# A change to a kernel

A Trainium2 kernel in raw Bass. Each change is traced through the code before it is run; then its result is given, and at the end why.

## The inputs

The reference program's inputs, by name, type and shape:

~~~text
L0_attn_x: float32 [2, 1024, 128]
L0_attn_Wq: float32 [128, 128]
L0_attn_Wk: float32 [128, 32]
L0_attn_Wv: float32 [128, 32]
L0_attn_Wo: float32 [128, 128]
L0_ffn_w_freq_real: float32 [128, 128]
L0_ffn_w_freq_imag: float32 [128, 128]
L0_ffn_bias: float32 [128]
L1_attn_W_qkv: float32 [128, 384]
L1_attn_W_out: float32 [128, 128]
L1_ffn_sim_matrix: float32 [128, 16]
L1_ffn_gates: float32 [16]
L1_ffn_q_proj: float32 [16, 128, 128]
L1_ffn_k_proj: float32 [16, 128, 128]
L1_ffn_v_proj: float32 [16, 128, 128]
L1_ffn_o_proj: float32 [16, 128, 128]
~~~

## The kernel

This version passes the check below. Parts that the changes do not touch are left out, as marked.

~~~python
from contextlib import ExitStack
import numpy as np
import concourse.bass as bass
from concourse import mybir
F32 = mybir.dt.float32
BF16 = mybir.dt.bfloat16
F32R = mybir.dt.float32r
ALU = mybir.AluOpType
ACT = mybir.ActivationFunctionType
AX_X = mybir.AxisListType.X
P = 128
D = 128
NB, S = 2, 1024
NT = NB * S // P
QUAD = 4
NQ = NT // QUAD
QN = QUAD * P
H, DH = 16, 8
G, HG = 4, 4
# ... lines 20 to 27 stand in the diff
K_MAX0 = N_BIAS + ROWS0
K_EXP0 = K_MAX0 + 2
STRIP = 32
NH = NB * H
NU = NH * KB
OW = S // 4
# ... lines 34 to 48 stand in the diff
def build(nc, x, wq, wk, wv, wo, w_re, w_im, bias, w_qkv, w_out, sim, gates, p_q, p_k, p_v, p_o,
          ident, c_cos, c_sin, c_nsin, slopes, kpos, rank, out):
    scale = float(DH) ** -0.5
# ... lines 52 to 59 stand in the diff
        def sem(name):
            return ctx.enter_context(nc.semaphore(name))
        ident_sb = sb("ident_sb", [P, P])
        ones = sb("ones", [P, P])
# ... lines 64 to 71 left out
        sim_sb, sim_n = sb("sim_sb", [P, E]), sb("sim_n", [P, E])
        gate_sb = sb("gate_sb", [P, E])
        share, bias_r = sb("share", [P, P], F32R), sb("bias_r", [P, D], F32R)
        rank_sb = sb("rank_sb", [P, E])
        half = sb("half", [P, NT])
        phalf = sb("phalf", [P, NT])
        xa = sb("xa", [P, NT, D])
# ... lines 79 to 88 stand in the diff
        rec0 = sb("rec0", [P, 2, H, 4])
        st = sb("st", [P, NQ, QUAD, 6])
# ... lines 91 to 95 left out
        def bank(n, count=1):
            return psum[n // 4][:, n % 4 * QN:(n % 4 + count) * QN]
        rt = [sb(f"rt{n}", [P, NT, E]) for n in range(6)]
# ... lines 99 to 102 left out
        k0 = sb("k0", [P, K_RING * S], F32R, first_attention)
# ... lines 104 to 106 left out
        mx_all = sb("mx_all", [P, 2, KB], F32, first_attention)
        mx_parts = sb("mx_parts", [P, 2, 2 * KB], F32R, first_attention)
# ... lines 109 to 118 stand in the diff
        attentions.close()
        k_stage = xb[:].rearrange("p t d -> p (t d)")[:, 0:S]
        slope_stage = xb[:].rearrange("p t d -> p (t d)")[:, S:S + H]
        w_hi = sb("w_hi", [P, E * (W3 + D)], F32R)
        w_lo = sb("w_lo", [P, E * (W3 + D)], F32R)
# ... lines 124 to 144 left out
        ld_c, ld_w1, ld_bias, ld_we = (sem(n) for n in ("ld_c", "ld_w1", "ld_bias", "ld_we"))
        w1_scaled, bias_step, bias_set = sem("w1_scaled"), sem("bias_step"), sem("bias_set")
        const_set = sem("const_set")
# ... lines 148 to 151 left out
        xT_ps = [sem(f"xT_ps{n}") for n in range(2)]
# ... lines 153 to 162 stand in the diff
        first_in, first_rest_in = sem("first_in"), sem("first_rest_in")
        reps_in = [sem(f"reps_in{n}") for n in range(K_RING)]
        max0_ps, max0_done, mx_all_set = sem("max0_ps"), sem("max0_done"), sem("mx_all_set")
        mx_hi_set, mx_parts_set, mx_T_ps = sem("mx_hi_set"), sem("mx_parts_set"), sem("mx_T_ps")
        mrow0_set = sem("mrow0_set")
        mrow0_in = [sem(f"mrow0_in{n}") for n in range(2)]
# ... lines 169 to 179 stand in the diff
        ln_var = [sem(f"ln_var{n}") for n in range(3)]
        ln_std = [sem(f"ln_std{n}") for n in range(3)]
# ... lines 182 to 189 stand in the diff
        lg_ps, gate_exp, nrm_root = sem("lg_ps"), sem("gate_exp"), sem("nrm_root")
# ... lines 191 to 195 left out
        w_hi_set, w_lo_set, op_hi_set = sem("w_hi_set"), sem("w_lo_set"), sem("op_hi_set")
# ... lines 197 to 204 left out
        z_ps, w_set, fin_var, fin_std, fin_set = (
# ... lines 206 to 213 stand in the diff
            return bank(4 * b + (2 if f or part else 0), 2)
        def flip_bank(q):
            return bank(2 * q)
# ... lines 217 to 222 left out
        def weight_piece(ap, i):
            n, e = i // 4, i % 4 * WE
            if n == 3:
                return ap[:, E * W3 + e * D:E * W3 + (e + WE) * D].rearrange("p (e n) -> p e n", e=WE)
            return ap[:, 0:E * W3].rearrange("p (e n) -> p e n", e=E)[:, e:e + WE, n * D:(n + 1) * D]
# ... lines 228 to 238 stand in the diff
            xv = x.rearrange("b (t p) d -> p (b t) d", p=P)
            for q in range(NQ):
                sp.dma_start(xa[:, q * QUAD:(q + 1) * QUAD, :], xv[:, q * QUAD:(q + 1) * QUAD, :]).then_inc(ld_x[q], 16)
                if q == 0:
                    sp.dma_start(ident_sb[:], ident).then_inc(ld_c, 16)
                    sp.dma_start(w_qkv0[:, 0, :], wq).then_inc(ld_c, 16)
                    sp.dma_start(w_qkv0[:, 1, :].rearrange("p (r n) -> p r n", r=HG),
                                 wk.unsqueeze(1).broadcast_to([P, HG, G * DH])).then_inc(ld_c, 16)
                    sp.dma_start(w_qkv0[:, 2, 0:G * DH], wv).then_inc(ld_c, 16)
# ... lines 248 to 250 left out
            for dst, src in ((cos_sb, c_cos), (sin_sb, c_sin), (nsin_sb, c_nsin), (wre_sb, w_re), (wim_sb, w_im)):
                sp.dma_start(dst[:], src).then_inc(ld_dft, 16)
            def store_q0(q):
# ... lines 254 to 264 stand in the diff
                    r0 = STRIP * (strip + a) + N_BIAS
                    sp.dma_start(q0[r0:r0 + ROWS0, g * HG * QN:(g + 1) * HG * QN].bitcast(F32),
                                 dq0[:, :, b, a, g * HG:(g + 1) * HG].rearrange("i d h n -> (i d) (h n)")
                                 ).then_inc(landed[c % K_RING], 16)
                    sp.dma_start(k0[r0:r0 + ROWS0, (c % K_RING) * S:(c % K_RING + 1) * S].bitcast(F32),
                                 dk0[:, :, c, :].rearrange("i d n -> (i d) n")).then_inc(landed[c % K_RING], 16)
            def load_first():
                for a in range(2):
                    r0 = STRIP * a + N_BIAS
# ... lines 274 to 277 left out
                for a in range(2):
                    r0 = STRIP * a + N_BIAS
# ... lines 280 to 286 left out
            def store_max(j):
                h = j % H
                sp.wait_ge(mrow0_set, j + 1)
                for a in range(2):
                    row = STRIP * (2 + a) + K_MAX0
                    dst = q0[row:row + 2, h * QN:(h + 1) * QN].bitcast(F32)
# ... lines 293 to 323 stand in the diff
            sp.wait_ge(rows_set, 2)
# ... lines 325 to 331 left out
            for dst, src in ((wo_sb, wo), (w_qkv1, w_qkv), (wout_sb, w_out), (sim_sb, sim), (rank_sb, rank)):
                sp.dma_start(dst[:], src).then_inc(ld_w1, 16)
            sp.dma_start(bias_sb[:], bias.unsqueeze(0).broadcast_to([P, D])).then_inc(ld_bias, 16)
            sp.dma_start(gate_sb[:], gates.unsqueeze(0).broadcast_to([P, E])).then_inc(ld_bias, 16)
            stored0(1)
            def load_piece(i):
                p, e = (p_q, p_k, p_v, p_o)[i // 4], i % 4 * WE
                sp.dma_start(weight_piece(big, i), p[e:e + WE].rearrange("e c h -> c e h")).then_inc(ld_we, 16)
            for j in range(NH):
                store_max(j)
                c = j // HG + 1
                if j % HG == 0 and K_RING <= c < NS:
                    sp.wait_ge(s0_ps, HG * KB * (c - K_RING + 1))
                    load_scores(c)
                c = (j + 2) // HG + 1
# ... lines 347 to 377 stand in the diff
                    at = sp.snap(q * QUAD)
                    sp.wait_ge(fin_set, q + 3)
                    sp.dma_start(out_t[:, bass.ds(at, QUAD), :], y_out[:, u]).then_inc(stored[u], 16)
# ... lines 381 to 383 left out
        def _(pool):
            steps = [0]
            def fill(ap, value):
                pool.memset(ap, value).then_inc(const_set, 1)
                steps[0] += 1
                pool.wait_ge(const_set, steps[0])
# ... lines 390 to 395 left out
            pool.tensor_copy(k0[:].rearrange("p (r n) -> p r n", n=S),
                             k_stage.unsqueeze(1).broadcast_to([P, K_RING, S])).then_inc(rows_set, 1)
            def store_k0(q):
                b, c0 = q // 2, (q % 2) * QN
# ... lines 400 to 413 stand in the diff
            for q in range(2):
                store_k0(q)
            pool.tensor_copy(q0[:, HG * QN:].rearrange("p (h n) -> p h n", n=QN),
                             slope_stage[:, HG:].unsqueeze(2).broadcast_to([P, H - HG, QN])).then_inc(rest_set, 1)
# ... lines 418 to 435 left out
            def second_parts(first, last):
                for n in range(first, last):
                    at = slice(n * WC, (n + 1) * WC)
                    pool.wait_ge(w_hi_set, n + 1)
                    pool.tensor_tensor(w_lo[:, at], big[:, at], w_hi[:, at].bitcast(F32), ALU.subtract).then_inc(
                        w_lo_set, 1)
            for j in range(NH):
# ... lines 443 to 445 left out
                parts = mx_parts[:, j % 2, :].rearrange("p (a o i) -> p o a i", a=2, o=2)
                top = mx_all[:, j % 2, :].rearrange("p (a i) -> p a i", a=2)
                pool.tensor_scalar(parts[:, 0], top, -1.0, None, ALU.mult).then_inc(mx_hi_set, 1)
                pool.wait_ge(mx_hi_set, j + 1)
# ... lines 450 to 476 stand in the diff
            second_parts(NWC // 2, 3 * NWC // 4)
            for b in range(NB):
                tiles = slice(b * KB, (b + 1) * KB)
                pool.wait_ge(nrm_ss[b], NQ // NB)
                pool.tensor_tensor(r1[0][:, tiles], r1[0][:, tiles], phalf[:, tiles], ALU.pow).then_inc(nrm_root, 1)
            second_parts(3 * NWC // 4, NWC)
            def op_second(t, a, u):
                pool.tensor_tensor(op_lo[:, a, u, :], xT[:, bass.ds(t * P, P)], op_hi[:, a, u, :].bitcast(F32),
                                   ALU.subtract).then_inc(xc_set, 1)
# ... lines 486 to 491 left out
            def k_second(t):
                pool.wait_ge(kq_sb, t + 4 + 1)
                pool.sem_inc(pool_step, 1)
                at = bass.ds(t * P, P)
# ... lines 496 to 567 left out
        def _(pe):
# ... lines 569 to 708 left out
            def qkv_products(q):
# ... lines 710 to 717 left out
                for t in range(QUAD):
                    for odd in range(2):
                        mm = pe.matmul(values[KSEG * odd:KSEG * (odd + 1), t * KSEG:(t + 1) * KSEG],
# ... lines 721 to 726 left out
            for n in range(-AHEAD, NU + 2):
# ... lines 728 to 750 left out
                elif k == 12:
# ... lines 752 to 757 stand in the diff
            ffn_products(1)
# ... lines 759 to 764 stand in the diff
            qkv_products(1)
            att_T(3)
# ... lines 767 to 787 stand in the diff
                    mm.then_inc(at_ps[1], 1)
                for q in range(NQ):
# ... lines 790 to 875 stand in the diff
                tiles_T(xb, q, bank(q)).then_inc(x3T_ps, 1)
            pe.wait_ge(sim_ready, 1)
            for t in range(NT):
                if t % KB == 0:
                    pe.wait_ge(x3T_sb, 2 * (t // KB) + 2)
                mm = pe.matmul(bank(7)[:, t * E:(t + 1) * E], xT[:, t * P:(t + 1) * P], sim_n[:], start=True, stop=True)
            mm.then_inc(lg_ps, 1)
            pe.wait_ge(w_lo_set, NWC)
# ... lines 884 to 888 left out
            def to_channels(pair, a):
                pe.wait_ge(tok_set, 2 * pair + 2)
                pe.wait_ge(kq_sb, 2 * pair + 2)
                for u in range(2):
                    for n in range(2):
                        mm = pe.transpose(bank(4 + a)[:, (2 * u + n) * P:(2 * u + n + 1) * P],
# ... lines 895 to 915 left out
            def scores(t, u):
                pe.wait_ge(q_set, t + 1)
                pe.wait_ge(p_set, t + 1)
                for i in range(2):
                    at = bass.ds(t // KB * S + i * QN, QN)
# ... lines 921 to 985 left out
        def _(act):
            def copy(dst, src):
                return act.activation(dst, src, ACT.Copy)
# ... lines 989 to 1032 left out
            def normalise(n, q, dst):
                act.wait_ge(ln_nb[n], q + 1)
                for t in range(QUAD):
                    ins = act.activation(dst[:, tile(q, t), :], res_bank(n, q)[:, t * D:(t + 1) * D], ACT.Identity,
                                         bias=nb[:, q, t:t + 1], scale=rstd[:, q, t:t + 1])
                ins.then_inc(ln_out[n], 1)
# ... lines 1039 to 1042 left out
            def x2_copy(q):
                act.wait_ge(xT_ps[1], q + 1)
                copy(xT[:, q * QN:(q + 1) * QN], flip_bank(q))
                if q >= 2:
                    act.wait_ge(qk_ps[1], q - 1)
                copy(xs[:, q % 2, :].rearrange("p (r two i) -> p r two i", two=2, i=16),
# ... lines 1049 to 1094 stand in the diff
                attT_copy(q, bank(q), at_ps[1], at_sb[1])
            def x3_copy(q):
                act.wait_ge(x3T_ps, q + 1)
                copy(xT[:].rearrange("p (t n) -> p t n", n=P)[:, tiles(q), :],
# ... lines 1099 to 1227 left out
        def _(dve):
            steps = [0]
            def link(ins):
                steps[0] += 1
                ins.then_inc(dve_step, 1)
                dve.wait_ge(dve_step, steps[0])
            dve.wait_ge(ld_c, 4 * 16)
            dve.tensor_scalar(w_qkv0[:, 0, :], w_qkv0[:, 0, :], scale, None, ALU.mult).then_inc(wq_scaled, 1)
            dve.wait_ge(ld_rows, 2 * 16)
            dve.tensor_copy(q0[:, 0:HG * QN].rearrange("p (h n) -> p h n", n=QN),
                            slope_stage[:, 0:HG].unsqueeze(2).broadcast_to([P, HG, QN])).then_inc(rows_set, 1)
            for q in range(NQ):
                dve.wait_ge(hi_set, q + 1)
                if q >= 2:
# ... lines 1242 to 1263 stand in the diff
                dve.wait_ge(max0_done, (j + 1) * KB)
                dve.reduce_max(mx_all[:, j % 2, :].rearrange("p (a i) -> p a i", a=2), mx2[:, j % 2], AX_X).then_inc(
                    mx_all_set, 1)
            for m in range(NU):
                j, i, kh = m // KB, m % KB // 2, m % 2
                dve.wait_ge(max0_ps, m + 1)
                dve.reduce_max(mx2[:, j % 2, :, i, kh], bank(2 * (m % 2), 2).rearrange("p (a n) -> p a n", a=2),
                               AX_X).then_inc(max0_done, 1)
                if m % KB == KB - 1:
                    head_max(j)
            def stats(n, q, ready):
                dve.wait_ge(ready, q + 1)
                for t in range(QUAD):
                    ins = dve.bn_stats(st[:, q, t, :], res_bank(n, q)[:, t * D:(t + 1) * D])
                link(ins)
                for t in range(QUAD):
                    ins = dve.bn_aggr(mv[:, q, t, :], st[:, q, t, :])
                link(ins)
                dve.tensor_scalar(ve[:, q, :], mv[:, q, :, 1], EPS, None, ALU.add).then_inc(ln_var[n], 1)
            def shift(n, q):
                dve.wait_ge(ln_std[n], q + 1)
                dve.scalar_tensor_tensor(out=nb[:, q, :], in0=mv[:, q, :, 0], scalar=-1.0, in1=rstd[:, q, :],
                                         op0=ALU.mult, op1=ALU.mult).then_inc(ln_nb[n], 1)
            def heads0(q, part):
                b, f = q // 2, q % 2
                at = slice(8 * part, 8 * part + 8)
                dve.wait_ge(ot0_ps, 2 * q + part + 1)
                o = half_banks(b, f, part).rearrange("p (h r c) -> p h r c", r=4, c=32)
                if b:
                    dve.wait_ge(ot0_read, 2 * f + part + 1)
                link(dve.reciprocal(rec0[:, f, at], o[:, :, :, DH]))
                dve.tensor_tensor(xT[:, q * QN:(q + 1) * QN].rearrange("p (r h d) -> p h r d", r=4, h=H)[:, at],
                                  o[:, :, :, 0:DH], rec0[:, f, at].unsqueeze(3).broadcast_to([P, 8, 4, DH]),
                                  ALU.mult).then_inc(ot0_read, 1)
# ... lines 1298 to 1303 left out
            def x2_copy(q):
                dve.wait_ge(xT_ps[1], q + 1)
                dve.tensor_copy(xT[:, q * QN:(q + 1) * QN], flip_bank(q))
                dve.tensor_copy(xs[:, q % 2, :].rearrange("p (r two i) -> p r two i", two=2, i=16),
                                kept(flip_bank(q), QN // 64)).then_inc(xT_sb[1], 1)
            def normalise(n, q, dst):
                dve.wait_ge(ln_nb[n], q + 1)
                for t in range(QUAD):
                    ins = dve.tensor_scalar(dst[:, tile(q, t), :], res_bank(n, q)[:, t * D:(t + 1) * D],
                                            rstd[:, q, t:t + 1], nb[:, q, t:t + 1], ALU.mult, ALU.add)
                ins.then_inc(ln_out[n], 1)
# ... lines 1315 to 1324 left out
            heads0(1, 1)
            ft_copy(0)
            at_copy(1)
            stats(1, 0, fm_ps)
            stats(0, 1, wo_ps[0])
# ... lines 1330 to 1375 stand in the diff
                link(dve.reciprocal(gate_sb[:], gate_sb[:]))
            def sim_scale():
                dve.wait_ge(sim_root_done, 1)
                link(dve.tensor_scalar(sim_n[:], sim_n[:], 1e-12, None, ALU.max))
# ... lines 1380 to 1410 stand in the diff
                shift(2, q - 1)
            shift(2, NQ - 1)
            for q in range(NQ - 1):
                xq, sq = xb[:, tiles(q), :], xa[:, tiles(q), :]
                dve.wait_ge(ln_out[2], q + 1)
                link(dve.tensor_tensor(sq, xq, xq, ALU.mult))
                dve.reduce_sum(r1[0][:, tiles(q)], sq, AX_X).then_inc(nrm_ss[q // 2], 1)
# ... lines 1418 to 1587 left out
~~~

## The check

Each version is built for the chip and then run in the instruction-level simulator with its race detector on. The run must end, and the outputs must be finite and agree with the reference within bounds. A version can fail by a data race, a semaphore race, a deadlock, NaN or inf, wrong values, a read of memory that it has not written, or a refusal by the build. The simulator fills memory that was never written with NaN and refuses most reads of bytes that still belong to an earlier tile.

## Change 1, to the kernel above

~~~diff
--- before.py
+++ after.py
@@ -20,8 +20,6 @@
 NS = NB * G
 KB = S // P
 SEG, KSEG = 128, 64
-PARTS = 3
-ROWS = PARTS * PARTS * DH
 N_BIAS = 2
 PAIRS = 3
 ROWS0 = PAIRS * DH
@@ -34,15 +32,12 @@
 P_RING = 8
 K_RING = 2
 AHEAD = 14
-MAX_ROW = ROWS
-K_MAX = ROWS
-K_EXP = ROWS + 2
-RING = 4
-STEPS = KB * HG
+HALF = 64
+NK = QN // 2
+M_RING = 2
 E = 16
 EPS = 1e-5
 W3 = 3 * D
-K_STORES = (1, PARTS)
 WC, NWC = 1024, 8
 WE, PIECES = 4, 16
 YR = 4
@@ -52,8 +47,6 @@
     scale_moe = float(D) ** -0.5
     dq0 = nc.dram_tensor("q_parts_0", [PAIRS, DH, NB, 2, H, QN], F32).ap()
     dk0 = nc.dram_tensor("k_parts_0", [PAIRS, DH, NS, S], F32).ap()
-    dq1 = nc.dram_tensor("q_parts_1", [PARTS * DH, NH, S], BF16).ap()
-    dk1 = nc.dram_tensor("k_parts_1", [PARTS * DH, NH, S // 2], BF16).ap()
     with ExitStack() as ctx:
         def sb(name, shape, dt=F32, over=ctx):
             return over.enter_context(nc.sbuf_tensor(name, shape, dt))
@@ -79,10 +72,13 @@
         xb = sb("xb", [P, NT, D])
         xT = sb("xT", [P, NT * P])
         probs = sb("probs", [P, 2, HG * S])
-        o_seg = probs[:, 1, :]
+        p_seg = probs[:, 0, 0:2 * S].rearrange("p (u n) -> p u n", u=2)
+        pT_seg = probs[:, 0, 2 * S:4 * S].rearrange("p (u n) -> p u n", u=2)
+        qk = probs[:, 1, 0:NQ * (QN + NK)].rearrange("p (q n) -> p q n", q=NQ)
+        k_heads = probs[:, 1, NQ * (QN + NK):].rearrange("p (u n) -> p u n", u=M_RING)
         probs0 = probs[:].rearrange("p a (u n) -> p (a u) n", n=S)
-        mx = sb("mx", [P, STEPS])
-        mrow = sb("mrow", [STEPS, 2, P], BF16)
+        mx = sb("mx", [P, 2, H])
+        row_sums, strip = sb("row_sums", [P, H]), sb("strip", [P, 8])
         attT = sb("attT", [P, 2, QN])
         xs = sb("xs", [P, 2, QN // 2])
         rec = sb("rec", [P, 2, H])
@@ -109,10 +105,7 @@
         mrow0 = sb("mrow0", [2 * KB, 2, P], F32R, first_attention)
         first_attention.close()
         attentions = ExitStack()
-        q_rep = sb("q_rep", [P, RING * HG * S], BF16, attentions)
-        k_rep1 = sb("k_rep1", [P, RING * HG * S // 2], BF16, attentions)
-        qk_r = sb("qk_r", [P, 2 * QN], F32, attentions)
-        qk_p = sb("qk_p", [P, 2, PARTS, 2 * QN], BF16, attentions)
+        sb("weight_space", [P, 2 * E * (W3 + D)], F32, attentions)
         v_blk = sb("v_blk", [P, NT * 8 * 32], F32, attentions)
         v_all = v_blk[:, 0:NS * KB * 32]
         big = sb("big", [P, NS * S], F32, attentions)
@@ -153,10 +146,9 @@
         xT_sb = [sem(f"xT_sb{n}") for n in range(2)]
         qk_ps = [sem(f"qk_ps{n}") for n in range(2)]
         hi_set, lo_set = sem("hi_set"), sem("lo_set")
-        part_set = [sem("part1_hi"), sem("part1_mid"), sem("qk_split1")]
-        qk_split = part_set[2]
-        q_out = [[sem(f"q_out{n}_{odd}") for odd in range(2)] for n in range(2)]
-        k_out = [[sem(f"k_out{n}_{odd}") for odd in range(2)] for n in range(2)]
+        strip_set, qk_set, k_heads_set = sem("strip_set"), sem("qk_set"), sem("k_heads_set")
+        q_out = [sem(f"q_out{odd}") for odd in range(2)]
+        k_out = [sem(f"k_out{odd}") for odd in range(2)]
         v_ps = [sem(f"v_ps{n}") for n in range(2)]
         v_sb = [sem(f"v_sb{n}") for n in range(2)]
         repm_in = [sem(f"repm_in{n}") for n in range(K_RING)]
@@ -169,11 +161,9 @@
         s0_ps, s0_free, p0_free, o0_free = (
             sem(n) for n in ("s0_ps", "s0_free", "p0_free", "o0_free"))
         ot0_ps, ot0_read = sem("ot0_ps"), sem("ot0_read")
-        seg_max_ps, seg_max_done, seg_max_all = sem("seg_max_ps"), sem("seg_max_done"), sem("seg_max_all")
-        mrow_set, mrow_in = sem("mrow_set"), sem("mrow_in")
-        seg_s_ps, seg_s_free, seg_p_free, seg_o_free = (
-            sem(n) for n in ("seg_s_ps", "seg_s_free", "seg_p_free", "seg_o_free"))
-        ot_ps, ot_read = sem("ot_ps"), sem("ot_read")
+        seg_ps, seg_max_done, seg_less, seg_exp = sem("seg_ps"), sem("seg_max_done"), sem("seg_less"), sem("seg_exp")
+        seg_pT_ps, seg_pT_sb, seg_out_ps = sem("seg_pT_ps"), sem("seg_pT_sb"), sem("seg_out_ps")
+        ot_read = sem("ot_read")
         at_ps = [sem(f"at_ps{n}") for n in range(2)]
         at_sb = [sem(f"at_sb{n}") for n in range(2)]
         wo_ps = [sem(f"wo_ps{n}") for n in range(2)]
@@ -182,8 +172,6 @@
         ln_nb = [sem(f"ln_nb{n}") for n in range(3)]
         ln_out = [sem(f"ln_out{n}") for n in range(3)]
         ft_ps, ft_sb, fm_ps = sem("ft_ps"), sem("ft_sb"), sem("fm_ps")
-        qk_read = sem("qk_read")
-        rep1_in = [sem(f"rep1_in{n}") for n in range(RING)]
         x3T_ps, x3T_sb = sem("x3T_ps"), sem("x3T_sb")
         sim_sq, sim_ss, sim_root, sim_root_done, sim_ready = (
             sem(n) for n in ("sim_sq", "sim_ss", "sim_root", "sim_root_done", "sim_ready"))
@@ -206,8 +194,6 @@
             sem(n) for n in ("z_ps", "w_set", "fin_var", "fin_std", "fin_set"))
         stored = [sem(f"stored{n}") for n in range(2)]
         out_t = out.rearrange("b (t p) d -> p (b t) d", p=P)
-        words = mybir.dt.uint32
-        two_ones = 0x3F803F80
         def o_bank():
             return bank(7)
         def half_banks(b, f, part):
@@ -228,11 +214,12 @@
         def kept(ap, units):
             return bass.AP(ap.tensor, ap.offset, [list(ap.ap[0]), [2 * 32, units], [32 + 1, 2], [2, 16]])
         def parts0_stored(engine, q):
-            engine.wait_ge(q_out[0][q % 2], q // 2 * PAIRS * 16)
-            engine.wait_ge(k_out[0][q % 2], q // 2 * PAIRS * 16)
-        def parts1_stored(engine, q):
-            engine.wait_ge(q_out[1][q % 2], q // 2 * PARTS * 16)
-            engine.wait_ge(k_out[1][q % 2], q // 2 * PARTS * 16)
+            engine.wait_ge(q_out[q % 2], q // 2 * PAIRS * 16)
+            engine.wait_ge(k_out[q % 2], q // 2 * PAIRS * 16)
+        def seg_bank(t, n, count=1):
+            return bank((4 if t >= 6 and t % 2 else 0) + n, count)
+        def before(t):
+            return t - 1 if t <= 6 else t - 2
         block = ctx.enter_context(nc.Block())
         @block.sync
         def _(sp):
@@ -254,11 +241,11 @@
                 for i, (part, ready) in enumerate(((qk_hi, hi_set), (qk_hi, hi_set), (qk_lo, lo_set))):
                     sp.wait_ge(ready, q + 1)
                     sp.dma_start(dq0[i, :, q // 2, q % 2].rearrange("d h n -> h d n"),
-                                 part[:, q % 2, 0:QN].bitcast(F32)).then_inc(q_out[0][q % 2], 16)
+                                 part[:, q % 2, 0:QN].bitcast(F32)).then_inc(q_out[q % 2], 16)
             def stored0(b):
                 for odd in range(2):
-                    sp.wait_ge(q_out[0][odd], (b + 1) * PAIRS * 16)
-                    sp.wait_ge(k_out[0][odd], (b + 1) * PAIRS * 16)
+                    sp.wait_ge(q_out[odd], (b + 1) * PAIRS * 16)
+                    sp.wait_ge(k_out[odd], (b + 1) * PAIRS * 16)
             def load_group(c, strip, landed):
                 b, g = c // G, c % G
                 for a in range(2):
@@ -293,31 +280,6 @@
                     sp.dma_start(dst.rearrange("o (r n) -> o r n", n=P),
                                  mrow0[KB * a:KB * (a + 1), j % 2, :].bitcast(F32)
                                  ).then_inc(mrow0_in[j % 2], 16)
-            def store_q1(q):
-                b, c0 = q // 2, (q % 2) * QN
-                for i in range(PARTS):
-                    sp.wait_ge(part_set[i], q + 1)
-                    sp.dma_start(dq1[i * DH:(i + 1) * DH, b * H:(b + 1) * H, c0:c0 + QN].rearrange("d h n -> h d n"),
-                                 qk_p[:, q % 2, i, 0:QN]).then_inc(q_out[1][q % 2], 16)
-            def stored1(b):
-                for odd in range(2):
-                    sp.wait_ge(q_out[1][odd], (b + 1) * PARTS * 16)
-                    sp.wait_ge(k_out[1][odd], (b + 1) * PARTS * 16)
-            def load_rep(s):
-                slot, n = s % RING, S * HG // 2
-                sp.dma_start(q_rep[0:ROWS, slot * HG * S:(slot + 1) * HG * S],
-                             dq1[:, s * HG:(s + 1) * HG].rearrange("r h n -> r (h n)").unsqueeze(1).broadcast_to(
-                                 [PARTS * DH, PARTS, HG * S])).then_inc(rep1_in[slot], 16)
-                part = dk1[:, s * HG:(s + 1) * HG].rearrange("(j d) h n -> d j (h n)", j=PARTS)
-                for i in range(PARTS):
-                    r0 = i * PARTS * DH
-                    sp.dma_start(k_rep1[r0:r0 + PARTS * DH, slot * n:(slot + 1) * n], part).then_inc(rep1_in[slot], 16)
-            def load_mrow(s):
-                at = (s % RING) * (HG * S)
-                sp.wait_ge(mrow_set, s + 1)
-                for part in range(2):
-                    dst = q_rep[MAX_ROW + part:MAX_ROW + part + 1, at:at + HG * S]
-                    sp.dma_start(dst.rearrange("o (r n) -> o r n", n=P), mrow[:, part, :]).then_inc(mrow_in, 16)
             for q in range(2):
                 store_q0(q)
             stored0(0)
@@ -347,31 +309,9 @@
                 if j % HG == 2 and K_RING <= c < NS:
                     sp.wait_ge(max0_ps, HG * KB * (c - K_RING + 1))
                     load_maxima(c)
-            for q in range(2):
-                store_q1(q)
-            sp.wait_ge(const_set, 9)
-            sp.wait_ge(s0_ps, NU)
-            stored1(0)
-            for s in range(2):
-                load_rep(s)
-            for s in range(2, RING):
-                load_rep(s)
-            for q in range(2, NQ):
-                store_q1(q)
-            load_mrow(0)
-            load_mrow(1)
             sp.wait_ge(ot0_ps, 2 * NQ)
-            for i in range(RING):
+            for i in range(PIECES):
                 load_piece(i)
-            stored1(1)
-            for s in range(NS - RING):
-                sp.wait_ge(seg_s_ps, 2 * (s + 1))
-                load_rep(s + RING)
-                load_mrow(s + 2)
-                for i in range(3):
-                    load_piece(RING + 3 * s + i)
-            for s in range(NS - RING + 2, NS):
-                load_mrow(s)
             with sp.Fori(0, NQ // 2) as i:
                 for u in range(2):
                     q = 2 * i + u
@@ -400,14 +340,7 @@
                 for j, (part, ready) in enumerate(((qk_hi, hi_set), (qk_lo, lo_set), (qk_hi, hi_set))):
                     pool.wait_ge(ready, q + 1)
                     pool.dma_start(dk0[j, :, b * G:(b + 1) * G, c0:c0 + QN].rearrange("d g n -> g d n"),
-                                   part[0:G * DH, q % 2, QN:2 * QN].bitcast(F32)).then_inc(k_out[0][q % 2], 16)
-            def store_k1(q):
-                b, n = q // 2, QN // 2
-                c0 = (q % 2) * n
-                for j in range(PARTS):
-                    pool.wait_ge(part_set[j], q + 1)
-                    pool.dma_start(dk1[j * DH:(j + 1) * DH, b * H:(b + 1) * H, c0:c0 + n].rearrange("d h n -> h d n"),
-                                   qk_p[:, q % 2, j, QN:QN + n]).then_inc(k_out[1][q % 2], 16)
+                                   part[0:G * DH, q % 2, QN:2 * QN].bitcast(F32)).then_inc(k_out[q % 2], 16)
             def root(n, q):
                 pool.wait_ge(ln_var[n], q + 1)
                 pool.tensor_tensor(rstd[:, q, :], ve[:, q, :], half[:, 0:QUAD], ALU.pow).then_inc(ln_std[n], 1)
@@ -450,27 +383,35 @@
                 pool.tensor_tensor(parts[:, 1], top, parts[:, 0].bitcast(F32), ALU.add).then_inc(mx_parts_set, 1)
                 if j == 2:
                     layer1_constants()
+            def head_keys(t):
+                q, at = t // QUAD, QN + t % QUAD * KSEG
+                if t == 0:
+                    pool.wait_ge(strip_set, 1)
+                pool.wait_ge(qk_set, q + 1)
+                if t >= M_RING:
+                    pool.wait_ge(seg_ps, t - M_RING + 1)
+                pool.tensor_tensor(k_heads[:, t % M_RING, :].rearrange("p (h k) -> p h k", h=8),
+                                   qk[:, q, at:at + KSEG].unsqueeze(1).broadcast_to([P, 8, KSEG]),
+                                   strip[:].unsqueeze(2).broadcast_to([P, 8, KSEG]), ALU.mult).then_inc(k_heads_set, 1)
             root(0, 0)
             root(1, 0)
             root(0, 1)
             pool.wait_ge(ln_std[0], 2)
-            pool.wait_ge(s0_ps, NU)
-            pool.wait_ge(max0_done, NU)
-            fill(k_rep1[64:96, :].bitcast(words), two_ones)
-            root(1, 1)
-            store_k1(0)
-            root(0, 2)
-            pool.wait_ge(ln_std[0], 3)
             pool.wait_ge(p0_free, NU)
             blocks(0, NS * KB)
-            store_k1(1)
+            head_keys(0)
+            root(1, 1)
+            head_keys(1)
+            root(0, 2)
             root(0, 3)
             root(1, 2)
+            head_keys(2)
             root(1, 3)
-            store_k1(2)
-            store_k1(3)
-            pool.wait_ge(sim_root, 1)
-            pool.tensor_tensor(sim_n[:], sim_n[:], phalf[:, 0:E], ALU.pow).then_inc(sim_root_done, 1)
+            for t in range(3, NT):
+                head_keys(t)
+                if t == 5:
+                    pool.wait_ge(sim_root, 1)
+                    pool.tensor_tensor(sim_n[:], sim_n[:], phalf[:, 0:E], ALU.pow).then_inc(sim_root_done, 1)
             second_parts(0, NWC // 2)
             for q in range(NQ):
                 root(2, q)
@@ -752,6 +693,40 @@
                     wo_products(1)
                 elif k == 15:
                     x2_T(0)
+            def seg_scores(t):
+                q, at = t // QUAD, t % QUAD * P
+                pe.wait_ge(k_heads_set, t + 1)
+                pe.wait_ge(v_sb[1], q + 1)
+                if t == 7:
+                    pe.wait_ge(sim_root, 1)
+                if t:
+                    pe.wait_ge(seg_less, before(t) + 1)
+                for half in range(2):
+                    rows = slice(HALF * half, HALF * half + HALF)
+                    mm = pe.matmul(seg_bank(t, half), qk[rows, q, at:at + P], k_heads[rows, t % M_RING, :],
+                                   start=True, stop=True)
+                mm.then_inc(seg_ps, 1)
+            def seg_T(t, half):
+                pe.wait_ge(seg_exp, t + 1)
+                pe.wait_ge(qk_set, NQ if t >= 7 else 2)
+                pe.wait_ge(v_sb[1], NQ if t >= 7 else 2)
+                if half or t:
+                    pe.wait_ge(seg_pT_sb, 2 * t + 1 if half else 2 * before(t) + 2)
+                for n in range(QUAD):
+                    at = (QUAD * half + n) * P
+                    mm = pe.transpose(seg_bank(t, 2)[:, n * P:(n + 1) * P], p_seg[:, t % 2, at:at + P], ident_sb[:])
+                mm.then_inc(seg_pT_ps, 1)
+            def seg_out(t):
+                pe.wait_ge(seg_pT_sb, 2 * t + 2)
+                if t:
+                    pe.wait_ge(ot_read, before(t) + 1)
+                for pair in range(8):
+                    mm = pe.matmul(seg_bank(t, 3)[:, pair * 32:(pair + 1) * 32], pT_seg[:, t % 2, pair * P:(pair + 1) * P],
+                                   vblk(t, pair), start=True, stop=True)
+                mm.then_inc(seg_out_ps, 1)
+            def vblk(g, pair):
+                at = ((g + KB) % NT * 8 + pair) * 32
+                return v_blk[:, at:at + 32]
             qkv_products(0)
             ffn_T(1)
             heads_T(1, 0, 0, 8)
@@ -759,6 +734,7 @@
             heads_T(1, 0, 8, 16)
             att_T(2)
             wo_products(2)
+            seg_scores(0)
             heads_T(1, 1, 0, 8)
             x2_T(1)
             heads_T(1, 1, 8, 16)
@@ -767,21 +743,39 @@
             ffn_T(2)
             wo_products(3)
             ffn_products(2)
+            seg_T(0, 0)
+            seg_scores(1)
+            seg_T(0, 1)
             ffn_T(3)
             x2_T(2)
+            seg_out(0)
             ffn_products(3)
+            seg_T(1, 0)
+            seg_scores(2)
+            seg_T(1, 1)
             qkv_products(2)
+            seg_out(1)
             x2_T(3)
+            seg_T(2, 0)
+            seg_scores(3)
+            seg_T(2, 1)
+            seg_out(2)
             qkv_products(3)
-            def heads_tile(t, source):
-                if t >= 8:
-                    pe.wait_ge(ot_read, t - 7)
-                for g in range(G):
-                    mm = pe.transpose(bank(t % 8)[:, g * P:(g + 1) * P], source(t, g), ident_sb[:])
-                mm.then_inc(ot_ps, 1)
+            pe.wait_ge(sim_sq, 1)
+            pe.wait_ge(qk_set, 3)
+            pe.matmul(flip_bank(2)[:, 0:E], ones[:], rt[0][:, 0, :], start=True, stop=True).then_inc(sim_ss, 1)
+            for t in range(3, NT):
+                ahead = t + 1 if t < 6 else t + 2
+                seg_T(t, 0)
+                if ahead < NT:
+                    seg_scores(ahead)
+                seg_T(t, 1)
+                seg_out(t)
+                if t == 5:
+                    seg_scores(7)
             def project(w):
                 for q in range(NQ):
-                    pe.wait_ge(ot_read, min(NT, max(4 * q + 4, 9 + q)))
+                    pe.wait_ge(ot_read, NT)
                     for t in range(QUAD):
                         mm = pe.transpose(bank(q)[:, t * P:(t + 1) * P], xT[:, (q * QUAD + t) * D:(q * QUAD + t + 1) * D],
                                           ident_sb[:])
@@ -790,86 +784,6 @@
                     add_rows(bank(4 + q), xa[:, tiles(q), :])
                     pe.wait_ge(at_sb[1], q + 1)
                     quad_products(bank(4 + q), attT[:, q % 2, :], w).then_inc(wo_ps[1], 1)
-            def seg_max(s, h):
-                slot = s % RING
-                n = s * (HG + 2) + h
-                if n >= 2:
-                    pe.wait_ge(seg_max_done, n - (h > 0))
-                for g in range(KB):
-                    mm = pe.matmul(bank(h % 2)[:, g * KSEG:(g + 1) * KSEG],
-                                   q_rep[0:K_MAX, slot * HG * S + h * S + g * SEG:slot * HG * S + h * S + (g + 1) * SEG],
-                                   k_rep1[0:K_MAX, (slot * HG + h) * S // 2 + g * KSEG:
-                                          (slot * HG + h) * S // 2 + (g + 1) * KSEG], start=True, stop=True)
-                mm.then_inc(seg_max_ps, 1)
-            def seg_rows(s):
-                pe.wait_ge(seg_max_all, s + 1)
-                pe.transpose(bank(0)[0:STEPS, 0:P], mx[:], ident_sb[:]).then_inc(seg_max_ps, 2)
-            def seg_scores(s, f):
-                slot = s % RING
-                pe.wait_ge(mrow_in, 32 * (s + 1))
-                if s:
-                    pe.wait_ge(seg_s_free, 2 * s - 1 + f)
-                for g in range(4 * f, 4 * f + 4):
-                    for h in range(HG):
-                        c = (g % 4) * 2 * SEG + (h // 2) * SEG
-                        mm = pe.matmul(bank(2 + 2 * f, 2)[KSEG * (h % 2):KSEG * (h % 2 + 1), c:c + SEG],
-                                       k_rep1[0:K_EXP, (slot * HG + h) * S // 2 + g * KSEG:
-                                              (slot * HG + h) * S // 2 + (g + 1) * KSEG],
-                                       q_rep[0:K_EXP, slot * HG * S + h * S + g * SEG:
-                                             slot * HG * S + h * S + (g + 1) * SEG],
-                                       start=True, stop=True, tile_position=(0, KSEG * (h % 2)))
-                mm.then_inc(seg_s_ps, 1)
-            def seg_out(s):
-                b, g4 = s // G, s % G
-                pe.wait_ge(seg_s_free, 2 * s + 2)
-                if s >= 2:
-                    pe.wait_ge(seg_o_free, s - 1)
-                for g in range(KB):
-                    for pr in range(2):
-                        j = (g % 2) * 2 + pr
-                        mm = pe.matmul(bank(6 + s % 2)[32 * j:32 * j + 32, (g // 2) * SEG:(g // 2 + 1) * SEG],
-                                       vblk(b * KB + g, g4 * 2 + pr),
-                                       probs[:, 0, (s % 2) * 2 * S + g * 2 * SEG + pr * SEG:
-                                             (s % 2) * 2 * S + g * 2 * SEG + (pr + 1) * SEG],
-                                       start=True, stop=True, tile_position=(0, 32 * j))
-                mm.then_inc(seg_p_free, 1)
-            def vblk(g, pair):
-                at = ((g + KB) % NT * 8 + pair) * 32
-                return v_blk[:, at:at + 32]
-            def rep1_wait(s):
-                pe.wait_ge(rep1_in[s % RING], (1 + PARTS) * 16 * (s // RING + 1))
-            pe.wait_ge(v_sb[1], NQ)
-            pe.wait_ge(qk_read, NQ)
-            pe.wait_ge(sim_sq, 1)
-            pe.matmul(bank(6)[:, 0:E], ones[:], rt[0][:, 0, :], start=True, stop=True).then_inc(sim_ss, 1)
-            for s in range(2):
-                rep1_wait(s)
-                for h in range(HG):
-                    seg_max(s, h)
-                seg_rows(s)
-            pe.wait_ge(sim_root, 1)
-            for s in range(NS):
-                more = s + 2 < NS
-                seg_scores(s, 0)
-                if more:
-                    rep1_wait(s + 2)
-                    seg_max(s + 2, 0)
-                    seg_max(s + 2, 1)
-                seg_scores(s, 1)
-                if more:
-                    seg_max(s + 2, 2)
-                    seg_max(s + 2, 3)
-                if s:
-                    seg_out(s - 1)
-                if more:
-                    seg_rows(s + 2)
-            seg_out(NS - 1)
-            def seg_heads(t, g):
-                s = t // KB * G + g
-                return o_seg[:, s * 512 + (t % KB // 2) * P:s * 512 + (t % KB // 2 + 1) * P]
-            pe.wait_ge(seg_o_free, NS)
-            for t in range(NT):
-                heads_tile(t, seg_heads)
             project(wout_sb)
             for q in range(NQ):
                 pe.wait_ge(ln_out[2], q + 1)
@@ -1049,46 +963,59 @@
                      kept(flip_bank(q), QN // 64)).then_inc(xT_sb[1], 1)
             def qkv1(q):
                 act.wait_ge(qk_ps[1], q + 1)
-                act.wait_ge(const_set, 8 if q < 2 else 12)
+                act.wait_ge(const_set, 8 if q < 2 else 11)
                 g0 = (q * QUAD + KB) % NT
                 vb = v_blk[:].rearrange("p (g r c) -> p g r c", g=NT, r=8)[:, g0:g0 + QUAD]
                 vp = res_bank(1, q)[:, QN // 2:QN].rearrange("p (g r d) -> p g r d", g=QUAD, r=8)
                 copy(vb[0:KSEG, :, :, 0:DH], vp[0:KSEG])
                 copy(vb[KSEG:P, :, :, 16:16 + DH], vp[KSEG:P]).then_inc(v_sb[1], 1)
-                if q >= 2:
-                    parts1_stored(act, q)
-                copy(qk_p[:, q % 2, 0, 0:QN + QN // 2], bank(2 * q, 2)[:, 0:QN + QN // 2]).then_inc(part_set[0], 1)
+                copy(qk[:, q, :], bank(2 * q, 2)[:, 0:QN + NK]).then_inc(qk_set, 1)
+            def seg_exp_of(t):
+                act.wait_ge(seg_less, t + 1)
+                act.activation(p_seg[:, t % 2, :], p_seg[:, t % 2, :], ACT.Exp).then_inc(seg_exp, 1)
+            def seg_T_copy(t, half):
+                act.wait_ge(seg_pT_ps, 2 * t + half + 1)
+                if t >= 2:
+                    act.wait_ge(seg_out_ps, t - 1)
+                copy(pT_seg[:, t % 2, half * QN:(half + 1) * QN], seg_bank(t, 2)).then_inc(seg_pT_sb, 1)
             normalise(0, 1, xb)
             qkv1(0)
             ft_copy(1)
             at_copy(2)
             normalise(1, 1, xa)
             x2_copy(1)
+            seg_exp_of(0)
+            normalise(0, 2, xb)
             qkv1(1)
-            normalise(0, 2, xb)
             at_copy(3)
             ft_copy(2)
+            seg_T_copy(0, 0)
             normalise(0, 3, xb)
+            seg_T_copy(0, 1)
             normalise(1, 2, xa)
             ft_copy(3)
             x2_copy(2)
+            seg_exp_of(1)
+            seg_T_copy(1, 0)
+            seg_T_copy(1, 1)
             normalise(1, 3, xa)
             qkv1(2)
             x2_copy(3)
+            seg_exp_of(2)
+            seg_T_copy(2, 0)
+            seg_T_copy(2, 1)
             qkv1(3)
             act.wait_ge(ld_bias, 32)
             act.activation(gate_sb[:], gate_sb[:], ACT.Exp, scale=-1.0).then_inc(gate_exp, 1)
-            for s in range(NS):
-                for f in range(2):
-                    act.wait_ge(seg_s_ps, 2 * s + f + 1)
-                    if s >= 2 and f == 0:
-                        act.wait_ge(seg_p_free, s - 1)
-                    act.activation(probs[:, 0, (s % 2) * 2 * S + f * S:(s % 2) * 2 * S + (f + 1) * S],
-                                   bank(2 + 2 * f, 2), ACT.Exp).then_inc(seg_s_free, 1)
-            act.wait_ge(ld_we, PIECES * 16)
-            act.wait_ge(seg_p_free, NS)
-            for n in range(NWC):
-                copy(w_hi[:, n * WC:(n + 1) * WC], big[:, n * WC:(n + 1) * WC]).then_inc(w_hi_set, 1)
+            for t in range(3, NT):
+                seg_exp_of(t)
+                for half in range(2):
+                    seg_T_copy(t, half)
+                if t == KB:
+                    act.wait_ge(ld_we, PIECES * 16)
+                if t >= KB:
+                    n = t - KB
+                    copy(w_hi[:, n * WC:(n + 1) * WC], big[:, n * WC:(n + 1) * WC]).then_inc(w_hi_set, 1)
             for q in range(NQ):
                 if q >= 2:
                     act.wait_ge(wo_ps[1], q - 1)
@@ -1242,22 +1169,13 @@
                     parts0_stored(dve, q)
                 dve.tensor_tensor(qk_lo[:, q % 2, :], bank(2 + 2 * (q % 2), 2), qk_hi[:, q % 2, :].bitcast(F32),
                                   ALU.subtract).then_inc(lo_set, 1)
-            def split(q):
-                n = QN + QN // 2
-                source = bank(2 * q, 2)[:, 0:n]
-                parts = [qk_p[:, q % 2, i, 0:n] for i in range(PARTS)]
-                dve.wait_ge(part_set[0], q + 1)
-                link(dve.tensor_tensor(qk_r[:, 0:n], source, parts[0], ALU.subtract))
-                dve.sem_inc(qk_read, 1)
-                link(dve.tensor_copy(parts[1], qk_r[:, 0:n]))
-                dve.sem_inc(part_set[1], 1)
-                link(dve.tensor_tensor(parts[2], qk_r[:, 0:n], parts[1], ALU.subtract))
-                dve.sem_inc(qk_split, 1)
             dve.wait_ge(dft_a, 1)
             dve.tensor_scalar(a_re[:], bank(0)[:, 0:P], 1.0 / D, None, ALU.mult).then_inc(dft_a_sb, 1)
             dve.tensor_scalar(a_im[:], bank(1)[:, 0:P], 1.0 / D, None, ALU.mult).then_inc(dft_a_sb, 1)
             dve.wait_ge(dft_m, 1)
             dve.tensor_tensor(m_sb[:], bank(0)[:, 0:P], ident_sb[:], ALU.add).then_inc(dft_m_sb, 1)
+            link(dve.reduce_sum(row_sums[:], ident_sb[:].rearrange("p (h d) -> p h d", d=DH), AX_X))
+            dve.tensor_tensor(strip[:], row_sums[:, 0:8], row_sums[:, 8:16], ALU.add).then_inc(strip_set, 1)
             def head_max(j):
                 if j >= 2:
                     dve.wait_ge(mx_parts_set, j - 1)
@@ -1330,46 +1248,27 @@
             shift(1, 0)
             normalise(1, 0, xa)
             shift(0, 1)
-            x2_copy(0)
-            heads0(2, 0)
-            stats(1, 1, fm_ps)
-            heads0(2, 1)
-            shift(1, 1)
-            split(0)
-            stats(0, 2, wo_ps[0])
-            heads0(3, 0)
-            shift(0, 2)
-            heads0(3, 1)
-            split(1)
-            stats(0, 3, wo_ps[0])
-            shift(0, 3)
-            stats(1, 2, fm_ps)
-            shift(1, 2)
-            stats(1, 3, fm_ps)
-            shift(1, 3)
-            split(2)
-            split(3)
-            def seg_max(s):
-                for h in range(HG):
-                    n = s * (HG + 2) + h
-                    dve.wait_ge(seg_max_ps, n + 1)
-                    dve.reduce_max(mx[:, h * KB:(h + 1) * KB], bank(h % 2).rearrange("p (g k) -> p g k", g=KB),
-                                   AX_X).then_inc(seg_max_done, 1)
-                dve.wait_ge(seg_max_done, s * (HG + 2) + HG)
-                dve.sem_inc(seg_max_all, 1)
-                n = s * (HG + 2) + HG
-                dve.wait_ge(seg_max_ps, n + 2)
-                if s:
-                    dve.wait_ge(mrow_in, 32 * s)
-                dve.tensor_scalar(mrow[:, 0, :], bank(0)[0:STEPS, 0:P], -1.0, None, ALU.mult).then_inc(seg_max_done, 1)
-                dve.wait_ge(seg_max_done, n + 1)
-                dve.scalar_tensor_tensor(out=mrow[:, 1, :], in0=bank(0)[0:STEPS, 0:P], scalar=-1.0, in1=mrow[:, 0, :],
-                                         op0=ALU.mult, op1=ALU.subtract).then_inc(seg_max_done, 1)
-                dve.wait_ge(seg_max_done, n + 2)
-                dve.sem_inc(mrow_set, 1)
+            def seg_less_max(t):
+                scores = seg_bank(t, 0, 2).rearrange("p (h k) -> p h k", h=H)
+                dve.wait_ge(seg_ps, t + 1)
+                dve.reduce_max(mx[:, t % 2, :], scores, AX_X).then_inc(seg_max_done, 1)
+                dve.wait_ge(seg_max_done, t + 1)
+                if t >= 2:
+                    dve.wait_ge(seg_pT_ps, 2 * (t - 1))
+                dve.tensor_tensor(p_seg[:, t % 2, :].rearrange("p (h k) -> p h k", h=H), scores,
+                                  mx[:, t % 2, :].unsqueeze(2).broadcast_to([P, H, KSEG]), ALU.subtract).then_inc(
+                    seg_less, 1)
+            def seg_o(t):
+                o = seg_bank(t, 3)[:, 0:8 * 32].rearrange("p (r two c) -> p r two c", two=2, c=16)
+                r = rec[:, t % 2, :].rearrange("p (r two) -> p r two", two=2)
+                dve.wait_ge(seg_out_ps, t + 1)
+                link(dve.reciprocal(r, o[:, :, :, DH]))
+                dve.tensor_tensor(xT[:, t * D:(t + 1) * D].rearrange("p (r two d) -> p r two d", two=2, d=DH),
+                                  o[:, :, :, 0:DH], r.unsqueeze(3).broadcast_to([P, 8, 2, DH]), ALU.mult).then_inc(
+                    ot_read, 1)
             def sim_norms():
                 dve.wait_ge(sim_ss, 1)
-                link(dve.tensor_copy(sim_n[:], bank(6)[:, 0:E]))
+                link(dve.tensor_copy(sim_n[:], flip_bank(2)[:, 0:E]))
                 dve.sem_inc(sim_root, 1)
                 dve.wait_ge(gate_exp, 1)
                 link(dve.tensor_scalar(gate_sb[:], gate_sb[:], 1.0, None, ALU.add))
@@ -1380,31 +1279,35 @@
                 link(dve.reciprocal(sim_n[:], sim_n[:]))
                 link(dve.tensor_tensor(sim_n[:], sim_sb[:], sim_n[:], ALU.mult))
                 dve.sem_inc(sim_ready, 1)
-            def seg_o(s):
-                dve.wait_ge(seg_p_free, s + 1)
-                dve.tensor_copy(o_seg[:, s * 512:(s + 1) * 512], bank(6 + s % 2)).then_inc(seg_o_free, 1)
-            seg_max(0)
+            x2_copy(0)
+            heads0(2, 0)
+            stats(1, 1, fm_ps)
+            heads0(2, 1)
+            shift(1, 1)
+            stats(0, 2, wo_ps[0])
+            seg_less_max(0)
+            shift(0, 2)
+            heads0(3, 0)
+            heads0(3, 1)
+            stats(0, 3, wo_ps[0])
+            shift(0, 3)
+            stats(1, 2, fm_ps)
+            shift(1, 2)
+            seg_less_max(1)
+            seg_o(0)
+            stats(1, 3, fm_ps)
+            shift(1, 3)
+            seg_less_max(2)
+            seg_o(1)
+            seg_less_max(3)
+            seg_o(2)
             sim_norms()
-            seg_max(1)
-            for s in range(NS):
-                if s + 2 < NS:
-                    seg_max(s + 2)
-                if s:
-                    seg_o(s - 1)
-                if s == 1:
+            for t in range(4, NT):
+                seg_less_max(t)
+                seg_o(t - 1)
+                if t == KB:
                     sim_scale()
-            seg_o(NS - 1)
-            def view1(t):
-                sp = t % 2
-                b = bank(t % 8).rearrange("p (g s h c) -> p g s h c", g=G, s=2, h=4)[:, :, sp]
-                return b[:, :, :, 0:DH], b[:, :, :, DH], rec[:, t % 2, :].rearrange("p (g h) -> p g h", g=G)
-            for t in range(NT):
-                dve.wait_ge(ot_ps, t + 1)
-                o, total, r = view1(t)
-                link(dve.reciprocal(r, total))
-                a = xT[:, t * D:(t + 1) * D]
-                dve.tensor_tensor(a.rearrange("p (g h d) -> p g h d", g=G, h=4), o,
-                                  r.unsqueeze(3).broadcast_to([P, G, 4, DH]), ALU.mult).then_inc(ot_read, 1)
+            seg_o(NT - 1)
             stats(2, 0, wo_ps[1])
             for q in range(1, NQ):
                 stats(2, q, wo_ps[1])
~~~

### Trace

1. The hunks in order.
- Constants: the RING, STEPS and K_STORES family goes; HALF=64, NK=256 and M_RING=2 come.
- DRAM: `dq1` and `dk1` go.
- SBUF: `p_seg`, `pT_seg`, `qk` and `k_heads` become views of `probs`; `mx` is reshaped; `mrow` goes; `row_sums` and `strip` come.
- Overlay: four tensors become `weight_space`.
- Semaphores: `q_out` and `k_out` flattened; `seg_*` (all but `seg_max_done`), `strip_set`, `qk_set`, `k_heads_set` new.
- Helpers: `seg_bank`, `before`.
- SP: layer-1 stores and loads go; all 16 `load_piece` calls follow `ot0_ps`.
- Pool: `head_keys`, one fill fewer.
- PE: `seg_scores`, `seg_T`, `seg_out`.
- ACT: the `qk` copy, `seg_exp_of`, `seg_T_copy`, early `w_hi` copies.
- DVE: `strip`, `seg_less_max`, `seg_o`; `sim_norms` reads bank 4.

2. Does the overlay move? Old bytes per partition: `q_rep` 4·4·1024·2 = 32768, `k_rep1` 16384, `qk_r` 4096, `qk_p` 2·3·1024·2 = 12288; total 65536. New: 2·16·512·4 = 65536. `v_blk` and `big` keep their place, and `w_hi` plus `w_lo` (32768 each) fill exactly `weight_space`. Persistent space shrinks (512 out, 96 in). No space fault.

3. Do the `probs` views fit? A half holds 4096 floats. `p_seg` takes 0:2048, `pT_seg` 2048:4096; `qk` takes 4·768 = 3072; `k_heads` has 1024 = 2·512. They are disjoint. Could layer 0 still read `probs0`? `qkv1(0)` waits `qk_ps[1]`, set after the layer-0 loop on PE, and the Trainium skill's TensorE page states that matmuls complete in program order. Later writers follow from that through `qk_set`, `seg_ps` or `seg_pT_ps`.

4. Is the arithmetic right? `row_sums[p,h]` is 1 at h = p//8; `strip[p,r]` adds columns r and r+8, so it is 1 where (p//8)%8 = r. A matmul over rows 64·half..+64 gives scores for heads 8·half+r, 64 keys each, one 512-column bank per half. Transposing p columns pair·128..+128 puts heads 2·pair and 2·pair+1 on partitions 0–63 and 64–127. `v_blk` holds the even head's values at columns 0:8 in rows 0–63 and the odd head's at 16:24 in rows 64–127, written by `copy(vb[0:KSEG...])` and its partner. `seg_o` reads `(r two c)` with c=16, total at DH=8, and stores head 2r+two. The layout agrees, and all operands are fp32.

5. Operand legality. `head_keys` on Pool touches only SBUF. `seg_less_max` has one PSUM input, `scores`, and SBUF `mx`. The reciprocal reads PSUM and writes SBUF. `seg_scores` has both operands on the same 64 rows; its two row tiles write different banks, which is what the PSUM page requires of different row tiles. It passes no `tile_position`, and whether the builder derives (64, 0) is not visible; nothing printed shows a refusal.

6. `const_set`: ACT now waits 11 rather than 12 for q ≥ 2. The removed SP line waited 9 for the `k_rep1` fill, so eight came earlier and `blocks(0, NS * KB)` makes the other three; 8+3 = 11. It agrees. `blocks` still follows `p0_free`.

7. Semaphore trips and slots.
- t=0: `seg_scores(0)` needs `k_heads_set` 1, which needs `qk_set` 1, so ACT has read banks 0 and 1.
- t=2: `head_keys` waits `seg_ps` 1, so slot 0 is free. `seg_less_max(2)` waits `seg_pT_ps` 2, both halves of tile 0. `seg_T_copy(2, ·)` waits `seg_out_ps` 1.
- t=15: `seg_pT_ps` 28 is tile 13's second half, `seg_out_ps` 14 is `seg_out(13)`. The counts match.

Does PE issue scores in tile order? 0,1,2,3, then loop t=3,4,5 gives 4,5,6 and the tail gives 7; t=6 gives 8, up to t=13 giving 15. In order.

8. PSUM banks. Tiles 0–6 use banks 0–3; from 7, odd tiles use 4–7. `before(8)` = 6 and `before(9)` = 7, the last users of the same banks.
- First use of 2 and 3: `seg_T(0,0)` waits `qk_set` and `v_sb[1]` at 2, so `qkv1(1)` has read them.
- Bank 4: PE waits `qk_set` 3 before the sim matmul; DVE copies it, links, then raises `sim_root`, which `seg_scores(7)` waits for. Bank 5 was read before `qk_set` 3.
- Banks 6 and 7: `seg_T(7,0)` waits 4 on both counts.
- `project` waits `ot_read` 16, after DVE's last PSUM read and, through `seg_out(15)`, ACT's last copy.

No unordered bank pair appears.

9. Deadlock, early part. DVE's `seg_less_max(0)` precedes `shift(0, 2)` and `heads0(3, 0)`; PE's `seg_scores(0)` precedes `heads_T(1, 1, 0, 8)`, and its key needs `qkv1(0)` and the early `strip_set`. Pool does `head_keys(0)`, then `root(1, 1)`, which `shift(1, 1)` needs, then `head_keys(1)`, which needs only `qk_set` 1. ACT's `normalise(0, 2)` precedes `qkv1(1)`; it needs `root(0, 2)`, free after `head_keys(1)`. `seg_T(0, 1)` waits `seg_T_copy(0, 0)`; the second copy stands behind `normalise(0, 3)`, which needs `wo_products(3)`, issued earlier. `x2_T(2)` needs `normalise(1, 2)`, after that copy. `head_keys(2)` needs `seg_ps` 1 and precedes `root(1, 3)`. `seg_out(2)` needs `ot_read` 2; `seg_o(1)` follows `seg_less_max(2)`, whose scores were issued before. No cycle.

10. Deadlock, steady part. `sim_norms` waits `sim_ss` and `gate_exp`; PE issues the sim matmul before `seg_T(3, 0)`, and `gate_exp` follows `qkv1(3)`. At t=6 PE's `seg_scores(8)` needs `seg_less` 7, from DVE trip 6, which needs `seg_pT_ps` 10, issued in PE trip 4. Pool's `sim_root` wait after `head_keys(5)` needs only `sim_norms`. Closed.

11. Does `seg_o` clobber `xT`? `seg_o(t)` writes quad t//4's columns; `qkv_products(t//4)` read them and precedes `seg_out(t)` on PE. `x2_copy(q)` wrote them before that read. Ordered.

12. Early weights. `load_piece` writes `big` after `ot0_ps` 8, every layer-0 head transpose. The `w_hi` copies wait `ld_we` 256, the full total, so partial DMA increments cannot satisfy it. The memory under `w_hi` has no layer-1 user now. `second_parts` still waits `w_hi_set`.

13. Names: ACT's `for half in range(2)` makes `half` local there; the printed user of the tensor is Pool's `root`. Unprinted lines could use a removed name; none shown does.

14. Forecast: nothing in the printed lines fails. The riskiest new access is `seg_scores(7)` into bank 4 while the similarity sum sits there, closed by `pe.wait_ge(sim_root, 1)` behind the linked copy. The remaining doubt is the row-64 matmul without `tile_position` and the unprinted lines. A pass is expected.

Verdict before the run: it passes the check (chance of passing: 85 in 100).

### Result

The version passed the check. It also gave the right result on a Trainium2 chip.

## Why change 1 passed

A near version deadlocked:

~~~text
DeadlockException: Deadlock detected!
simulate(): machine quiescent with 10 timeline(s) still parked — deadlock:
  Core 0: DVE waits for PL, PL waits for PE, PE waits for ACT, ACT waits for DVE.
  The program has branches, so an instruction said to be still to come may never run.
  Core 0: DVE is stuck at I-9096 (TensorScalarPtr, kernel.py:1277): sim_root_done (Sem196) is 0 and must be >= 1. PL I-615 (TensorTensor, kernel.py:413) would add 1, but comes 5 instructions after I-607, where PL is stuck.
[cut]
~~~

From that version to this one:

~~~diff
--- before.py
+++ after.py
@@ -410,6 +410,7 @@
             for t in range(3, NT):
                 head_keys(t)
-            pool.wait_ge(sim_root, 1)
-            pool.tensor_tensor(sim_n[:], sim_n[:], phalf[:, 0:E], ALU.pow).then_inc(sim_root_done, 1)
+                if t == 5:
+                    pool.wait_ge(sim_root, 1)
+                    pool.tensor_tensor(sim_n[:], sim_n[:], phalf[:, 0:E], ALU.pow).then_inc(sim_root_done, 1)
             second_parts(0, NWC // 2)
             for q in range(NQ):
~~~

The easiest place to break is the similarity power on Pool. DVE's `sim_scale()` runs at `t == KB` (8) and waits for `sim_root_done`, so Pool must raise it before any `head_keys` that needs DVE to go beyond trip 8. The line `if t == 5:` does that. `head_keys(5)` needs only `qk_set` 2 and `seg_ps` 4, and `sim_root` comes from `sim_norms()`, ahead of DVE's trip 4.

The near version put the same wait and power after the whole loop, behind `head_keys(15)`, which needs `seg_ps` 14. By hand count, DVE parked in `sim_scale` has given `seg_less` 9. ACT then stops at the exponential of tile 9 and PE at `seg_T(9, 0)`. PE has issued scores up to tile 10, so `seg_ps` is 11, and `head_keys(13)`, needing 12, likely is where Pool stops.

The message shows this ring: DVE waits for PL, PL for PE, PE for ACT, ACT for DVE, with `sim_root_done` at 0 and the power I-615 still behind stuck I-607. The rule comes from code and message: Pool's queue is in order, so a signal placed behind waits that need its own receiver to have passed its wait for that signal never fires.

The trace in hindsight. The forecast was right. Step 10 came nearest: "Pool's `sim_root` wait after `head_keys(5)` needs only `sim_norms`" recounts correctly. It tested only how Pool gets past that wait. It did not follow `sim_root_done` into `sim_scale` at trip 8, where the near version stopped, so the decisive risk was only half closed. Steps 3 and 6 rested on left-out lines: the increment of `qk_ps[1]`, and the three increments of `blocks`. Step 5's doubt about the row-64 matmul without `tile_position` is settled, by the build and by the right result on the chip; step 13's doubt about removed names is settled by the build.

To carry over. When one in-order engine feeds a loop and also a side result, check that the side result is issued before any loop item whose wait needs the consumer to have passed its own wait for that result. Follow both the wait and the semaphore it answers with.
